# A change to a kernel

A Trainium2 kernel in raw Bass. Each change is traced through the code before it is run; then its result is given, and at the end why.

## The inputs

From the reference program:

~~~python
kernel_name = 'mk_adj_preln_d4_adj_r2_9343b9'
~~~

The reference program's inputs, by name, type and shape:

~~~text
x: float32 [32, 256, 512]
adj: float32 [256, 256]
L0_gnn_wq: float32 [256]
L0_gnn_wk: float32 [256]
L0_gnn_bm: float32 [256]
L1_gnn_W_lang: float32 [512, 512]
L1_gnn_W_grav: float32 [512, 512]
L1_gnn_W_V: float32 [512, 512]
L1_gnn_W_O: float32 [512, 512]
L1_gnn_gate_logit: float32 []
L1_gnn_log_sigma: float32 []
L2_gnn_bias: float32 [512]
L3_gnn_W_lang: float32 [512, 512]
L3_gnn_W_grav: float32 [512, 512]
L3_gnn_W_V: float32 [512, 512]
L3_gnn_W_O: float32 [512, 512]
L3_gnn_gate_logit: float32 []
L3_gnn_log_sigma: float32 []
~~~

## The kernel

This version passes the check below. Parts that the changes do not touch are left out, as marked.

~~~python
from contextlib import ExitStack
import concourse.bass as bass
from concourse import mybir
F32 = mybir.dt.float32
F16 = mybir.dt.float16
U32 = mybir.dt.uint32
ALU = mybir.AluOpType
ACT = mybir.ActivationFunctionType
AX_X = mybir.AxisListType.X
P = 128
DVE_STEPS, ACT_STEPS, POOL_STEPS = 23, 1, 1
LN_EPS = 1e-5
EPS = 1e-8
SLOPE = 0.01
H_SCALE = 256.0
W_TOP = 8.0
PT_SCALE = 0.5
E_SCALE = 16384.0
K_SCALE = 1024.0
ORDER = {
    "pe": """
        W0AD W0MR W0SQ0 W0SQ1 W0SQ2 W0SQ3 W1MR W1SQ0 W1SQ1 W1SQ2 b3G0 b3G1 W1SQ3 W2MR W2TU b3L0 b3L1 W3PR0 W3PR1
# ... lines 23 to 30 left out
        b3CG A0EH0 b3CL W4HI A0EV2 A0EH1 A0EV3 A0EH2 W5CO b3EG A0EH3 b3KL W5HI W6CO A0SR A0AT0 A0AT1 b3V0 b3V1
        b3KT W7CO A1T0 A1T1 A1G0 A1G1 b3ST W7HI B0H0 B0H1 B0AH0 A1L0 B0AH1 B0QK A1L1 B0UV B0EV0 B0EV1 A1CG B0EH0
        A1CL B0EV2 B0EH1 B0EV3 B0EH2 B0EH3 A1EG A1KL B0SR B0AT0 B0AT1 A1KT A1V0 A1V1 B1T0 B1T1 B1G0 B1G1 B1L0
        B1L1 A2H0 A2H1 B1CG B1CL B1EG B1KL A3T0 A3T1 B1V0 B1V1 B1KT A3G0 A3G1 A3L0 A3L1 B2H0 B2H1 A3CG A3CL A3EG
        A3V0 A3KL A3V1 A3KT B3T0 B3T1 B3G0 A3ST B3G1""",
    "dve": """
        W0MX A0BS0 A0BS1 A0ST A0N W0SC W0SQ b3G0 A0H0 W0AD W1MX W1SC A0H1 W0LO W2MX W2SC W1LO W3MX W3SC b3G1
        b3L0 A0AH0 A0QM W1FA W3LO A0Q b3L1 b3DG A0AH1 W4MX W4SC A0E0 A0E1 W4LO b3DL A0E2 A0E3 W5MX A0E4 b3RW
        b3RL W5SC A0SM b3BG W5LO b3K A0AT0 A0AT1 A0X0 A0X1 A1BS0 b3V0 b3V1 A1BS1 A1ST b3KT A1N b3Y0 b3Y1 W6MX
        A1T0 A1T1 B0BS0 B0BS1 B0ST W6SC W3FA W7LO B0N B0H0 B0H1 A1G0 A1G1 A1L0 B0QM B0AH0 B0Q A1L1 A1DG B0AH1
        B0E0 B0E1 A1DL B0E2 B0E3 B0E4 A1RW A1RL B0SM A1BG B0AT0 A1K B0AT1 B0X0 B0X1 B1BS0 B1BS1 A1V0 A1V1 B1ST
        A1KT B1N B1T0 B1T1 A1Y0 A1Y1 A2BS0 B1G0 A2BS1 B1G1 B1L0 A2ST A2N A2H0 A2H1 A2S0 B1L1 B1DG A3BS0 A2S1
        A3BS1 A3ST B1DL A3N B1RW B1RL B1BG B1K A3T0 A3T1 B1V0 B1KT B1V1 A3G0 A3G1 B1Y0 B2BS0 B1Y1 B2BS1 B2ST B2N
        B2H0 B2H1 A3L0 A3L1 A3DG B2S0 B2S1 B3BS0 B3BS1 B3ST A3DL B3N A3RW A3RL A3BG A3K A3V0 A3V1 A3KT B3T0 B3T1
        A3Y0 A3Y1""",
    "pool": """
        W0CO W0OF A0ST A0SE0 b3DL A0SE1 A1ST B0ST B0SE0 A1DL B0SE1 B1ST A2ST A2XB0 A2XB1 A3ST B1DL B2ST B2XB0
        B2XB1 B3ST A3DL""",
    "load": """
        W0C A0X W0M W1M W2M W3M B0X W4M W5M W6M W7M""",
}
class Signal:
    def __init__(self, ctx, nc, name, per, unit=1):
        self.sems = [ctx.enter_context(nc.semaphore(f"{name}_{'ab'[s]}")) for s in range(2)]
        self.per, self.unit = per, unit
    def __getitem__(self, slot):
        return self.sems[slot]
    def at(self, sample, n):
        return sample * (self.per * self.unit) + n * self.unit
class Chain(Signal):
    def __init__(self, ctx, nc, name, per):
        super().__init__(ctx, nc, name, per)
        self.n = [0, 0]
    def link(self, eng, ins, slot, sample):
        self.n[slot] += 1
        ins.then_inc(self[slot], 1)
        eng.wait_ge(self[slot], self.at(sample, self.n[slot]))
    def end_sample(self, slot):
        assert self.n[slot] == self.per, (self.n[slot], self.per)
        self.n[slot] = 0
def later(sample):
    return not isinstance(sample, int) or sample > 0
def build(nc, x, adj, wq, wk, bm, w_lang1, w_grav1, w_v1, w_o1, gate1, sigma1, bias2,
          w_lang3, w_grav3, w_v3, w_o3, gate3, sigma3, out):
    B, C, N = x.shape
    CT, NT, DT = C // P, N // P, N // P
    PAIRS = B // 2
    x_dram = x.rearrange("b (t p) n -> b p t n", p=P)
    out_dram = out.rearrange("b (t p) n -> b p t n", p=P)
    with ExitStack() as ctx:
        def sb(name, shape, dt=F32):
            return ctx.enter_context(nc.sbuf_tensor(name, shape, dt))
        def one(name):
            return ctx.enter_context(nc.semaphore(name))
        def signal(name, per, unit=1):
            return Signal(ctx, nc, name, per, unit)
# ... lines 87 to 91 left out
        adjT = [sb(f"adjT_{p}", [P, CT, C], F16) for p in "hl"]
        adj2 = [sb(f"adj2_{p}", [P, CT, C], F16) for p in "hl"]
        wqk_f = sb("wqk_f", [P, CT, 2])
        wqk = [sb(f"wqk_{p}", [P, CT, 2], F16) for p in "hl"]
        bm_col = sb("bm_col", [P, CT])
        bias_row = sb("bias_row", [P, N])
        weight = {}
        for layer in (1, 3):
            for name in ("lang", "grav", "vo"):
                weight[name, layer] = [sb(f"w_{name}{layer}_{p}", [P, DT, N], F16) for p in "hl"]
        MATS = ["adj", "qk", "lang1", "grav1", "vo1", "lang3", "grav3", "vo3"]
        SCALE_SETS = [["adj", "qk"], ["lang1"], ["grav1"], ["vo1"], ["lang3"], ["grav3"], ["vo3"]]
        scale = sb("scale", [P, len(MATS), 1])
# ... lines 105 to 107 left out
        scratch = sb("scratch", [P, 3, 2])
        def s_of(name):
            return scale[:, MATS.index(name), :]
        def i_of(name):
            return inv[:, MATS.index(name), :]
        qk_unscale = sb("qk_unscale", [P, 1])
        l0_unscale = sb("l0_unscale", [P, 1])
        l2_unscale = sb("l2_unscale", [P, 1])
        inv_gates = sb("inv_gates", [P, 2, 2])
        eps_gate = sb("eps_gate", [P, 2])
        norm_floor = sb("norm_floor", [P, 2])
        two_c = sb("two_c", [P, 2])
        v_unscale = sb("v_unscale", [P, 2])
        gl = sb("gl", [P, 4])
        small = sb("small", [P, 10])
        def both(name, shape, dt=F32):
            return [sb(f"{name}_{c}", shape, dt) for c in "ab"]
        def both2(name, shape):
            return [[sb(f"{name}{p}_{c}", shape, F16) for p in "hl"] for c in "ab"]
        xin = both("xin", [P, CT, N])
        xs = both("xs", [P, CT, N])
        t_ln = both("t_ln", [P, CT, N])
        xb = both("xb", [P, CT, N])
# ... lines 131 to 135 left out
        PT = both2("PT", [P, NT, C])
        qk = both("qk", [P, NT, 2])
        qm = both("qm", [P, 1])
        Q = both("Q", [P, 1])
# ... lines 140 to 146 left out
        E = both("E", [P, NT, N])
# ... lines 148 to 156 left out
        KT = [[e[:, CT, :].rearrange("p (t c) -> p t c", t=CT) for e in E16[s]] for s in range(2)]
        def tile_of(buf, n):
            return [buf[s][:, n, :].rearrange("p (t c) -> p t c", t=CT) for s in range(2)]
# ... lines 160 to 177 left out
        bank = [[ctx.enter_context(nc.psum_tensor(f"bank{b}_{c}", [P, 512], F32)) for b in range(4)]
                for c in "ab"]
        xin_landed = signal("xin_landed", 1, 16)
        x_stored = signal("x_stored", 1, 16)
        x1_done = signal("x1_done", 2)
        x2_done = signal("x2_done", 2)
        x4_done = signal("x4_done", 2)
        xb_done = signal("xb_done", 2)
        stats_done = signal("stats_done", 4)
        rstd_done = signal("rstd_done", 4)
        t_done = signal("t_done", 8)
        hh_done = signal("hh_done", 4)
        hl_done = signal("hl_done", 4)
        pt_done = signal("pt_done", 2)
# ... lines 192 to 249 left out
        LOADS = 16 * 9
        w_landed = [one(f"w_landed_{k}") for k in range(4)]
        c_landed = one("c_landed")
        consts_made = one("consts_made")
# ... lines 254 to 260 left out
        tile_ps = one("tile_ps")
        copied = one("copied")
        w_hi = one("w_hi")
        w_lo = one("w_lo")
        prep_exp = one("prep_exp")
        prep_chain = one("prep_chain")
        JOBS = []
        for layer, wl, wg, wo, wv in ((1, w_lang1, w_grav1, w_o1, w_v1), (3, w_lang3, w_grav3, w_o3, w_v3)):
            JOBS += [(wl, "square", f"lang{layer}"), (wg, "square", f"grav{layer}"), (wo, "keep", None),
                     (wv, "multiply", f"vo{layer}")]
        def splits(k):
            return DT * sum(how != "keep" for _, how, _ in JOBS[:k])
        def copies(k):
            return DT * k
        def set_of(name):
            return next(n for n, names in enumerate(SCALE_SETS) if name in names)
        def tile_bank(tile):
            return bank[1][tile % 3]
        def run(eng, name, steps):
            def write(i, slots):
                for step in ORDER[name].split():
                    if step[0] in slots:
                        number = int(step[-1]) if step[-1].isdigit() else 0
                        do = steps[step[2:].rstrip("0123456789")]
                        do(int(step[0] != "A"), i - (step[0] == "b"), int(step[1]), number)
            write(0, "WAB")
            with eng.Fori(1, PAIRS) as i:
                write(i, "bAB")
            write(PAIRS, "b")
        block = ctx.enter_context(nc.Block())
        @block.sync
        def _(sp):
            def load(s, j, layer, n):
                if later(j):
                    sp.wait_ge(x1_done[s], x1_done.at(j, 0))
                sp.dma_start(xin[s][:], x_dram[2 * j + s]).then_inc(xin_landed[s], 16)
            def load_small(s, j, layer, n):
                with nc.allow_non_contiguous_dma(reason="a few small vectors"):
                    sp.dma_start(adj_sb[:], adj.rearrange("(t p) m -> p t m", p=P)).then_inc(c_landed, 16)
                    sp.dma_start(wqk_f[:, :, 0], wq.rearrange("(t p) -> p t", p=P)).then_inc(c_landed, 16)
                    sp.dma_start(wqk_f[:, :, 1], wk.rearrange("(t p) -> p t", p=P)).then_inc(c_landed, 16)
                    sp.dma_start(bm_col[:], bm.rearrange("(t p) -> p t", p=P)).then_inc(c_landed, 16)
                    sp.dma_start(bias_row[:], bias2.partition_broadcast(P)).then_inc(c_landed, 16)
                    for k, a in enumerate((gate1, gate3, sigma1, sigma3)):
                        sp.dma_start(gl[:, k:k + 1], a.to_broadcast((P, 1))).then_inc(c_landed, 16)
            def load_matrix(s, j, job, n):
                if job >= 4:
                    sp.wait_ge(w_lo, splits(min(job - 3, 4)) if job < 6 else splits(4))
                w = JOBS[job][0].rearrange("(t p) n -> p t n", p=P)
                for half in range(2):
                    sp.dma_start(staging[job % 4][half], w[:, 2 * half:2 * half + 2, :]).then_inc(w_landed[job % 4], 16)
            run(sp, "load", {"X": load, "C": load_small, "M": load_matrix})
        @block.tensor
        def _(pe):
            HI_LO = ((0, 0), (0, 1), (1, 0))
            def terms(tiles, late):
                every = [(t, a, b) for t in range(tiles) for a, b in HI_LO]
                lo = [x for x in every if (late != "right" and x[1]) or (late != "left" and x[2])]
                return [x for x in every if x not in lo], lo
            def multiply(to, left, right, sums, start=False, stop=False, shared=False):
                for n, (t, a, b) in enumerate(sums):
                    mm = pe.matmul(to, left(a, t), right(b, t), start=start and n == 0,
                                   stop=stop and n == len(sums) - 1, skip_group_check=shared)
                return mm
# ... lines 325 to 344 left out
            def q_k_rows(s, j, layer, n):
                pe.wait_ge(qm_done[s], qm_done.at(j, 1))
                pe.transpose(bank[s][2][:, P:2 * P], qm[s][:, 0:1].to_broadcast((P, P)), ident[:])
                for nt in range(NT):
                    mm = pe.transpose(bank[s][3][:, nt * P:(nt + 1) * P],
                                      qk[s][:, nt, 1:2].to_broadcast((P, P)), ident[:])
                mm.then_inc(qmr_done[s], 1)
# ... lines 352 to 365 left out
            def sums(s, j, layer, n):
                pe.wait_ge(esum_done[s], esum_done.at(j, 1))
                for mt in range(NT):
                    mm = pe.matmul(bank[s][2][:, mt:mt + 1], esum[s][:, 0, mt * P:(mt + 1) * P], ones[:],
                                   start=True, stop=True)
                mm.then_inc(scol_done[s], 1)
            def sums_row(s, j, layer, n):
                pe.wait_ge(rs0_done[s], rs0_done.at(j, 1))
                for mt in range(NT):
                    mm = pe.transpose(bank[s][3][:, mt * P:(mt + 1) * P],
                                      rs0[s][:, mt:mt + 1].to_broadcast((P, P)), ident[:])
                mm.then_inc(rsr_done[s], 1)
            def turn(s, j, layer, n):
                for ct in range(CT):
                    pe.wait_ge(t_done[s], t_done.at(j, 2 * layer + ct + 1))
                    for dt in range(DT):
                        mm = pe.transpose(bank[s][dt // 2][:, (dt % 2) * C + ct * P:(dt % 2) * C + (ct + 1) * P],
                                          t_ln[s][:, ct, dt * P:(dt + 1) * P], ident[:])
                        if ct == CT - 1 and dt % 2 == 1:
                            mm.then_inc(hT_ps[s], 1)
# ... lines 386 to 436 left out
            def norm_rows(s, j, layer, n):
                pe.wait_ge(rsl_done[s], rsl_done.at(j, layer // 2 + 1))
                for mt in range(CT):
                    mm = pe.transpose(bank[s][0][:, mt * P:(mt + 1) * P],
                                      rsl[s][:, mt:mt + 1].to_broadcast((P, P)), ident[:])
                mm.then_inc(row_ps[s], 1)
# ... lines 443 to 455 left out
            def turn_k(s, j, layer, n):
                for nt in range(CT):
                    pe.wait_ge(K_done[s], K_done.at(j, CT * (layer // 2) + nt + 1))
                    for mt in range(CT):
                        mm = pe.transpose(bank[s][3][:, mt * C + nt * P:mt * C + (nt + 1) * P],
                                          Km[s][:, nt, mt * P:(mt + 1) * P], ident[:])
                mm.then_inc(kt_ps[s], 1)
# ... lines 463 to 470 left out
                for nt in range(CT):
                    mm = multiply(bank[s][nt][:], lambda a, mt: KT[s][a][:, mt, nt * P:(nt + 1) * P],
                                  lambda b, mt: vv[s][b][:, mt, :], terms_of, start=part == 0, stop=part == 1)
                    if part == 1:
                        mm.then_inc(y_ps[s], 1)
            def support(s, j, layer, n):
                pe.wait_ge(hh_done[s], hh_done.at(j, 4))
                hi, lo = terms(CT, "right")
                left = lambda mt: lambda a, nt: adj2[a][:, nt, mt * P:(mt + 1) * P]
                right = lambda b, nt: h[s][b][:, nt, :]
                for mt in range(CT):
                    multiply(bank[s][mt][:], left(mt), right, hi, start=True)
                pe.wait_ge(hl_done[s], hl_done.at(j, 4))
                for mt in range(CT):
                    multiply(bank[s][mt][:], left(mt), right, lo, stop=True).then_inc(y_ps[s], 1)
            def adj_turn(s, j, layer, n):
                pe.wait_ge(c_landed, LOADS)
                pe.wait_ge(consts_made, 4)
                for ct in range(CT):
                    for ot in range(CT):
                        mm = pe.transpose(bank[0][3][:, ct * C + ot * P:ct * C + (ot + 1) * P],
                                          adj_sb[:, ot, ct * P:(ct + 1) * P], ident[:])
                mm.then_inc(adj_turned, 1)
            def max_rows(s, j, k, n):
                pe.wait_ge(consts_made, 4)
                pe.wait_ge(max_found, k + 1)
                if k:
                    pe.wait_ge(scaled, k)
                for i, name in enumerate(SCALE_SETS[k]):
                    m = MATS.index(name)
                    mm = pe.transpose(bank[1][3][:, i * P:(i + 1) * P], abs_max[:, m:m + 1].to_broadcast((P, P)),
                                      ident[:])
                mm.then_inc(max_row, 1)
            def bank_free(tile):
                if tile >= 3:
                    pe.wait_ge(copied, tile - 2)
            def matrix_square(s, j, job, dt):
                pe.wait_ge(w_landed[job % 4], 32 * (job // 4 + 1))
                bank_free(job * DT + dt)
                for kt in range(DT):
                    w = staging[job % 4][kt // 2][:, kt % 2, :]
                    mm = pe.matmul(tile_bank(job * DT + dt)[:, 0:(DT - dt) * P], w[:, dt * P:(dt + 1) * P],
                                   w[:, dt * P:N], start=kt == 0, stop=kt == DT - 1)
                mm.then_inc(tile_ps, 1)
            def matrix_turn(s, j, job, n):
                pe.wait_ge(w_landed[job % 4], 32 * (job // 4 + 1))
                for dt in range(DT):
                    bank_free(job * DT + dt)
                    for et in range(DT):
                        mm = pe.transpose(tile_bank(job * DT + dt)[:, et * P:(et + 1) * P],
                                          staging[job % 4][et // 2][:, et % 2, dt * P:(dt + 1) * P], ident[:])
                    mm.then_inc(tile_ps, 1)
            def matrix_product(s, j, job, dt):
                pe.wait_ge(w_landed[job % 4], 32 * (job // 4 + 1))
                pe.wait_ge(copied, copies(job))
                bank_free(job * DT + dt)
                for kt in range(DT):
                    mm = pe.matmul(tile_bank(job * DT + dt)[:],
                                   staging[job % 4][kt // 2][:, kt % 2, dt * P:(dt + 1) * P],
                                   wo_t[kt], start=kt == 0, stop=kt == DT - 1)
                mm.then_inc(tile_ps, 1)
# ... lines 532 to 537 left out
        def _(act):
            def h_hi(s, j, layer, ct):
                act.wait_ge(t_done[s], t_done.at(j, 2 * layer + ct + 1))
                act.activation(h[s][0][:, ct, :], t_ln[s][:, ct, :], ACT.Relu).then_inc(hh_done[s], 1)
            def adj_h_hi(s, j, layer, b):
                act.wait_ge(pt_done[s], pt_done.at(j, b + 1))
                act.activation(PT[s][0][:, 2 * b:2 * b + 2, :], bank[s][b][:], ACT.Copy,
                               scale=PT_SCALE / H_SCALE).then_inc(pth_done[s], 1)
            def q_k(s, j, layer, n):
                act.wait_ge(qk_done[s], qk_done.at(j, 1))
                act.activation(qk[s][:], bank[s][2][:, 0:2 * NT], ACT.Copy,
                               scale=qk_unscale[:]).then_inc(qkc_done[s], 1)
            def u_v(s, j, layer, n):
                act.wait_ge(Q_done[s], Q_done.at(j, 1))
                act.activation(ea[s][:], qd[s][:], ACT.Exp)
                act.activation(eb[s][:], qd[s][:], ACT.Exp, scale=SLOPE)
                act.activation(r12[s][:, 0, :], bank[s][3][:], ACT.Relu, scale=-1.0, bias=nQ[s][:])
                act_chain.link(act, act.activation(r12[s][:, 1, :], bank[s][3][:], ACT.Relu, bias=Q[s][:]), s, j)
                act.activation(uv[s][:], r12[s][:], ACT.Exp, scale=SLOPE - 1.0).then_inc(uv_done[s], 1)
            def exp_v(s, j, layer, nt):
                if nt == 0:
                    act.wait_ge(uv_done[s], uv_done.at(j, 1))
                if nt > 1:
                    act.wait_ge(e_done[s], e_done.at(j, nt - 1))
                act.activation(tmp[s][:, nt % 2, :], uv[s][:, 1, :], ACT.Copy,
                               scale=eb[s][:, nt:nt + 1]).then_inc(ev_done[s], 1)
            def e_hi(s, j, layer, nt):
                act.wait_ge(e_done[s], e_done.at(j, nt + 1))
                act.activation(E16[s][0][:, nt, :], E[s][:, nt, :], ACT.Copy, scale=E_SCALE).then_inc(eh_done[s], 1)
            def sums_row(s, j, layer, n):
                act.wait_ge(rsr_done[s], rsr_done.at(j, 1))
                act.activation(rsx[s][:], bank[s][3][:], ACT.Copy).then_inc(rsx_done[s], 1)
            def attended(s, j, layer, ot):
                act.wait_ge(om_done[s], om_done.at(j, ot + 1))
                act.activation(orl[s][:, ot, :], orl[s][:, ot, :], ACT.Relu, scale=l0_unscale[:],
                               bias=bm_col[:, ot:ot + 1]).then_inc(orl_done[s], 1)
            def turned_hi(s, j, layer, b):
                act.wait_ge(hT_ps[s], hT_ps.at(j, 2 * (layer // 2) + b + 1))
                act.activation(hT[s][0][:, 2 * b:2 * b + 2, :], bank[s][b][:], ACT.Relu).then_inc(hTh_done[s], 1)
            def project_hi(which):
                def step(s, j, layer, half):
                    z, b0, k = (zg, 2, 0) if which == "grav" else (zl, 0, 2)
                    act.wait_ge(z_ps[s], z_ps.at(j, 4 * (layer // 2) + k + half + 1))
                    act.activation(z[s][0][:, 2 * half:2 * half + 2, :], bank[s][b0 + half][:], ACT.Copy,
                                   scale=1.0 / H_SCALE).then_inc(zh_done[s], 1)
                return step
            def grav_copy(s, j, layer, n):
                li = layer // 2
                act.wait_ge(dgg_done[s], dgg_done.at(j, li + 1))
                for nt in range(CT):
                    a = act.activation(Ag[s][:, nt, :], bank[s][2][:, nt * C:(nt + 1) * C], ACT.Identity,
                                       bias=dgg[s][:, nt:nt + 1])
                a.then_inc(ag_done[s], 1)
            def lang_copy(s, j, layer, n):
                act.wait_ge(gl_ps[s], gl_ps.at(j, layer // 2 + 1))
                act.activation(Al[s][:], bank[s][3][:], ACT.Copy).then_inc(al_done[s], 1)
            def gauss(s, j, layer, n):
                li = layer // 2
                act.wait_ge(gsum_ps[s], gsum_ps.at(j, li + 1))
                act.wait_ge(bg_done[s], bg_done.at(j, li + 1))
                for nt in range(CT):
                    a = act.activation(Eg[s][:, nt, :], bank[s][2][:, nt * C:(nt + 1) * C], ACT.Exp,
                                       scale=two_c[:, li:li + 1], bias=bg[s][:, nt:nt + 1])
                a.then_inc(eg_done[s], 1)
            def lang_normed(s, j, layer, n):
                act.wait_ge(rdl_done[s], rdl_done.at(j, layer // 2 + 1))
                for nt in range(CT):
                    a = act.activation(Kl[s][:, nt, :], Bl[s][:, nt, :], ACT.Copy, scale=rdeg[s][:, 0, nt:nt + 1])
                a.then_inc(kl_done[s], 1)
            def values_hi(s, j, layer, half):
                act.wait_ge(v_ps[s], v_ps.at(j, 2 * (layer // 2) + half + 1))
                act.activation(vv[s][0][:, half, :], bank[s][1 + half][:], ACT.Copy,
                               scale=1.0 / H_SCALE).then_inc(vh_done[s], 1)
            def k_hi(s, j, layer, n):
                act.wait_ge(kt_ps[s], kt_ps.at(j, layer // 2 + 1))
                act.activation(KT[s][0][:], bank[s][3][:], ACT.Copy).then_inc(kth_done[s], 1)
            def store(s, j, layer, n):
                act.wait_ge(x4_done[s], x4_done.at(j, 2))
                act.dma_start(out_dram[2 * j + s], xs[s][:]).then_inc(x_stored[s], 16)
                act_chain.end_sample(s)
            def gate_exp(s, j, layer, n):
                act.wait_ge(c_landed, LOADS)
                act.activation(small[:, 0:2], gl[:, 0:2], ACT.Exp, scale=-1.0).then_inc(prep_exp, 1)
                act.activation(small[:, 2:4], gl[:, 2:4], ACT.Exp).then_inc(prep_exp, 1)
            def adj_split_hi(s, j, layer, n):
                act.wait_ge(scaled, 1)
                act.activation(wqk[0][:], wqk_f[:], ACT.Copy, scale=s_of("qk")).then_inc(adj_hi, 1)
                act.wait_ge(adj_turned, 1)
                act.activation(adjT[0][:], bank[0][3][:], ACT.Copy, scale=s_of("adj")).then_inc(adj_hi, 1)
                act.wait_ge(squared, 2)
                act.activation(adj2[0][:], Kl[0][:], ACT.Copy).then_inc(adj_hi, 1)
# ... lines 629 to 646 left out
            def matrix_hi(s, j, job, n):
                how, name = JOBS[job][1:]
                act.wait_ge(scaled, set_of(name) + 1)
                act.wait_ge(copied, copies(job + 1))
                for dt in range(DT):
                    d0, src = (dt * P, square_f) if how == "square" else (0, product_f)
                    act.activation(weight[name[:-1], int(name[-1])][0][:, dt, d0:N], src[dt // 2][:, dt % 2, d0:N],
                                   ACT.Copy, scale=s_of(name)).then_inc(w_hi, 1)
# ... lines 655 to 661 left out
        def _(dve):
            def source(s, layer):
                return xin[s] if layer == 0 else xs[s]
            def statistics(s, j, layer, ct):
                if layer == 0:
                    dve.wait_ge(xin_landed[s], xin_landed.at(j, 1))
                elif layer != 3:
                    made = x1_done if layer == 1 else x2_done
                    dve.wait_ge(made[s], made.at(j, ct + 1))
                a = dve.bn_stats(stats[s][:, ct, :], source(s, layer)[:, ct, :])
                if ct == CT - 1:
                    dve_chain.link(dve, a, s, j)
            def mean_and_variance(s, j, layer, n):
                dve.tensor_copy(carry[s][:], stats[s][:, 0, 0:1])
                for ct in range(CT):
                    a = dve.bn_aggr(mv[s][:, ct, :], stats[s][:, ct, :])
                dve_chain.link(dve, a, s, j)
                dve.tensor_scalar(var_in[s][:], mv[s][:, :, 1], LN_EPS, 1.0 / (H_SCALE * H_SCALE),
                                  ALU.add, ALU.mult).then_inc(stats_done[s], 1)
            def normalise(s, j, layer, n):
                if layer == 0 and s == 1 and not later(j):
                    dve.wait_ge(w_lo, splits(len(JOBS)))
                dve.wait_ge(rstd_done[s], rstd_done.at(j, layer + 1))
                for ct in range(CT):
                    dve.tensor_scalar(t_ln[s][:, ct, :], source(s, layer)[:, ct, :], mv[s][:, ct, 0:1],
                                      rstd[s][:, ct:ct + 1], ALU.subtract, ALU.mult).then_inc(t_done[s], 1)
            def h_lo(s, j, layer, ct):
                dve.wait_ge(hh_done[s], hh_done.at(j, layer + ct + 1))
                dve.scalar_tensor_tensor(h[s][1][:, ct, :], t_ln[s][:, ct, :], 0.0, h[s][0][:, ct, :],
                                         ALU.max, ALU.subtract).then_inc(hl_done[s], 1)
            def adj_h_lo(s, j, layer, b):
                dve.wait_ge(pth_done[s], pth_done.at(j, b + 1))
                dve.scalar_tensor_tensor(PT[s][1][:, 2 * b:2 * b + 2, :], bank[s][b][:], PT_SCALE / H_SCALE,
                                         PT[s][0][:, 2 * b:2 * b + 2, :], ALU.mult, ALU.subtract).then_inc(ptl_done[s], 1)
            def q_max(s, j, layer, n):
                dve.wait_ge(qkc_done[s], qkc_done.at(j, 1))
                dve.tensor_reduce(qm[s][:], qk[s][:, :, 0], AX_X, ALU.max).then_inc(qm_done[s], 1)
            def q_less(s, j, layer, n):
                dve.wait_ge(qmr_done[s], qmr_done.at(j, 1))
                dve_chain.link(dve, dve.tensor_reduce(Q[s][:], bank[s][2][:, P:2 * P], AX_X, ALU.max), s, j)
                dve.tensor_scalar(nQ[s][:], Q[s][:], -1.0, None, ALU.mult)
                dve.tensor_scalar(qd[s][:], qk[s][:, :, 0], Q[s][:], None, ALU.subtract).then_inc(Q_done[s], 1)
            def exponentials(s, j, layer, nt):
                if nt < NT:
                    dve.wait_ge(ev_done[s], ev_done.at(j, nt + 1))
                    dve.scalar_tensor_tensor(E[s][:, nt, :], uv[s][:, 0, :], ea[s][:, nt:nt + 1],
                                             tmp[s][:, nt % 2, :], ALU.mult, ALU.max).then_inc(e_done[s], 1)
                if nt > 0:
                    dve.wait_ge(eh_done[s], eh_done.at(j, nt))
                    dve.scalar_tensor_tensor(E16[s][1][:, nt - 1, :], E[s][:, nt - 1, :], E_SCALE,
                                             E16[s][0][:, nt - 1, :], ALU.mult, ALU.subtract).then_inc(el_done[s], 1)
            def sums(s, j, layer, n):
                dve.wait_ge(scol_done[s], scol_done.at(j, 1))
                dve.reciprocal(rs0[s][:], bank[s][2][:, 0:NT]).then_inc(rs0_done[s], 1)
            def attended(s, j, layer, ot):
                dve.wait_ge(rsx_done[s], rsx_done.at(j, 1))
                dve.wait_ge(out_done[s], out_done.at(j, 1))
                dve.tensor_tensor(orl[s][:, ot, :], bank[s][ot][:], rsx[s][:], ALU.mult).then_inc(om_done[s], 1)
            def add_0(s, j, layer, ot):
                if later(j) and ot == 0:
                    dve.wait_ge(x_stored[s], x_stored.at(j, 0))
                dve.wait_ge(orl_done[s], orl_done.at(j, ot + 1))
                dve.tensor_tensor(xs[s][:, ot, :], orl[s][:, ot, :], xin[s][:, ot, :], ALU.add).then_inc(x1_done[s], 1)
            def turned_lo(s, j, layer, b):
                dve.wait_ge(hTh_done[s], hTh_done.at(j, 2 * (layer // 2) + b + 1))
                dve.scalar_tensor_tensor(hT[s][1][:, 2 * b:2 * b + 2, :], bank[s][b][:], 0.0,
                                         hT[s][0][:, 2 * b:2 * b + 2, :], ALU.max, ALU.subtract).then_inc(hTl_done[s], 1)
            def project_lo(which):
                def step(s, j, layer, half):
                    z, b0, k = (zg, 2, 0) if which == "grav" else (zl, 0, 2)
                    dve.wait_ge(zh_done[s], zh_done.at(j, 4 * (layer // 2) + k + half + 1))
                    dve.scalar_tensor_tensor(z[s][1][:, 2 * half:2 * half + 2, :], bank[s][b0 + half][:], 1.0 / H_SCALE,
                                             z[s][0][:, 2 * half:2 * half + 2, :],
                                             ALU.mult, ALU.subtract).then_inc(zlo_done[s], 1)
                return step
            def grav_norms(s, j, layer, n):
                li = layer // 2
                dve.wait_ge(gg_ps[s], gg_ps.at(j, li + 1))
                for nt in range(CT):
                    a = dve.scalar_tensor_tensor(diag[s][:, 0, nt, :], bank[s][2][:, nt * (C + P):nt * (C + P) + P],
                                                 -1.0, ident[:], ALU.mult, ALU.mult, accum_out=dgg[s][:, nt:nt + 1])
                a.then_inc(dgg_done[s], 1)
                dve.wait_ge(dgg_done[s], dgg_done.at(j, li + 1))
                dve.tensor_scalar(bg[s][:], dgg[s][:], two_c[:, li:li + 1], None, ALU.mult).then_inc(bg_done[s], 1)
            def lang_norms(s, j, layer, n):
                li = layer // 2
                dve.wait_ge(al_done[s], al_done.at(j, li + 1))
                for nt in range(CT):
                    a = dve.scalar_tensor_tensor(diag[s][:, 1, nt, :], Al[s][:, nt, nt * P:(nt + 1) * P],
                                                 2.0, ident[:], ALU.mult, ALU.mult, accum_out=dgl[s][:, nt:nt + 1])
                dve_chain.link(dve, a, s, j)
                dve.tensor_scalar(nrm[s][:], dgl[s][:], norm_floor[:, li:li + 1], None, ALU.max).then_inc(nrm_done[s], 1)
            def lang_rows(s, j, layer, n):
                li = layer // 2
                dve.wait_ge(row_ps[s], row_ps.at(j, li + 1))
                dve.scalar_tensor_tensor(floor_l[s][:], nrm[s][:], eps_gate[:, li:li + 1], rsl[s][:], ALU.mult, ALU.mult)
                dve.tensor_tensor(row_adj[s][:], adj_off[:], bank[s][0][:, 0:C].unsqueeze(1).to_broadcast((P, CT, C)),
                                  ALU.mult).then_inc(row_adj_done[s], 1)
            def lang_kernel(s, j, layer, n):
                li = layer // 2
                dve.wait_ge(lsum_ps[s], lsum_ps.at(j, li + 1))
                dve.wait_ge(row_adj_done[s], row_adj_done.at(j, li + 1))
                for nt in range(CT):
                    a = dve.scalar_tensor_tensor(Bl[s][:, nt, :], bank[s][3][:, nt * C:(nt + 1) * C], 0.0,
                                                 row_adj[s][:, nt, :], ALU.max, ALU.mult,
                                                 accum_out=deg[s][:, 0, nt:nt + 1])
                dve_chain.link(dve, a, s, j)
                dve_chain.link(dve, dve.scalar_tensor_tensor(deg[s][:, 0, :], deg[s][:, 0, :], inv_gates[:, li, 0:1],
                                                             floor_l[s][:], ALU.mult, ALU.max), s, j)
                dve.reciprocal(rdeg[s][:, 0, :], deg[s][:, 0, :]).then_inc(rdl_done[s], 1)
            def grav_kernel(s, j, layer, n):
                li = layer // 2
                dve.wait_ge(eg_done[s], eg_done.at(j, li + 1))
                for nt in range(CT):
                    a = dve.scalar_tensor_tensor(Bg[s][:, nt, :], Eg[s][:, nt, :], 1.0, adj_off[:, nt, :],
                                                 ALU.min, ALU.mult, accum_out=deg[s][:, 1, nt:nt + 1])
                dve_chain.link(dve, a, s, j)
                dve_chain.link(dve, dve.tensor_scalar(deg[s][:, 1, :], deg[s][:, 1, :], EPS, inv_gates[:, li, 1:2],
                                                      ALU.max, ALU.mult), s, j)
                dve_chain.link(dve, dve.reciprocal(rdeg[s][:, 1, :], deg[s][:, 1, :]), s, j)
            def mixture(s, j, layer, n):
                li = layer // 2
                dve.wait_ge(kl_done[s], kl_done.at(j, li + 1))
                for nt in range(CT):
                    a = dve.scalar_tensor_tensor(Km[s][:, nt, :], Bg[s][:, nt, :], rdeg[s][:, 1, nt:nt + 1],
                                                 Kl[s][:, nt, :], ALU.mult, ALU.add)
                    a.then_inc(K_done[s], 1)
            def values_lo(s, j, layer, half):
                dve.wait_ge(vh_done[s], vh_done.at(j, 2 * (layer // 2) + half + 1))
                dve.scalar_tensor_tensor(vv[s][1][:, half, :], bank[s][1 + half][:], 1.0 / H_SCALE, vv[s][0][:, half, :],
                                         ALU.mult, ALU.subtract).then_inc(vl_done[s], 1)
            def k_lo(s, j, layer, n):
                dve.wait_ge(kth_done[s], kth_done.at(j, layer // 2 + 1))
                dve.tensor_tensor(KT[s][1][:], bank[s][3][:].rearrange("p (t c) -> p t c", t=CT), KT[s][0][:],
                                  ALU.subtract).then_inc(ktl_done[s], 1)
            def add_1_3(s, j, layer, nt):
                li = layer // 2
                done = x2_done if layer == 1 else x4_done
                dve.wait_ge(y_ps[s], y_ps.at(j, (0 if layer == 1 else 4) + nt + 1))
                dve.scalar_tensor_tensor(xs[s][:, nt, :], bank[s][nt][:], v_unscale[:, li:li + 1], xs[s][:, nt, :],
                                         ALU.mult, ALU.add).then_inc(done[s], 1)
                if layer == 3 and nt == CT - 1:
                    dve_chain.end_sample(s)
            def add_2(s, j, layer, mt):
                dve.wait_ge(y_ps[s], y_ps.at(j, 2 + mt + 1))
                dve.wait_ge(xb_done[s], xb_done.at(j, mt + 1))
                dve_chain.link(dve, dve.scalar_tensor_tensor(xs[s][:, mt, :], bank[s][mt][:], l2_unscale[:],
                                                             xb[s][:, mt, :], ALU.mult, ALU.add), s, j)
            prep_steps = [0]
            def link(ins):
                prep_steps[0] += 1
                ins.then_inc(prep_chain, 1)
                dve.wait_ge(prep_chain, prep_steps[0])
            def find_max(s, j, k, n):
                names = SCALE_SETS[k]
                m0 = MATS.index(names[0])
                if k == 0:
# ... lines 819 to 821 left out
                    dve.tensor_reduce(abs_max[:, 1:2], wqk_f[:].rearrange("p t k -> p (t k)"), AX_X, ALU.max,
                                      apply_absolute_value=True).then_inc(max_found, 1)
                    return
                name = names[0]
# ... lines 826 to 832 left out
                dve.tensor_reduce(abs_max[:, m0:m0 + 1], part_max[:, m0, :], AX_X, ALU.max).then_inc(max_found, 1)
            def find_scale(s, j, k, n):
                m0, width = MATS.index(SCALE_SETS[k][0]), len(SCALE_SETS[k])
                a, b = scratch[:, 0, 0:width], scratch[:, 1, 0:width]
                dve.wait_ge(max_row, k + 1)
                rows = bank[1][3][:, 0:width * P].rearrange("p (m c) -> p m c", m=width)
                link(dve.tensor_reduce(a, rows, AX_X, ALU.max))
                link(dve.tensor_scalar(b.bitcast(U32), a.bitcast(U32), 0x7F800000, None, ALU.bitwise_and))
                link(dve.tensor_scalar(inv[:, m0:m0 + width, 0], b, 2.0 ** -100, 1.0 / W_TOP, ALU.max, ALU.mult))
                dve.reciprocal(scale[:, m0:m0 + width, 0], inv[:, m0:m0 + width, 0]).then_inc(scaled, 1)
                dve.wait_ge(scaled, k + 1)
            def adj_square(s, j, layer, n):
                dve.tensor_scalar(Bl[0][:], adj_sb[:], s_of("adj"), None, ALU.mult).then_inc(squared, 1)
                dve.wait_ge(squared, 1)
                dve.tensor_tensor(Kl[0][:], Bl[0][:], Bl[0][:], ALU.mult).then_inc(squared, 1)
                dve.tensor_scalar(qk_unscale[:], i_of("qk"), 1.0 / H_SCALE, None, ALU.mult)
                dve.tensor_scalar(l0_unscale[:], i_of("adj"), 1.0 / (PT_SCALE * E_SCALE), None, ALU.mult)
                dve.scalar_tensor_tensor(l2_unscale[:], i_of("adj"), 1.0 / H_SCALE, i_of("adj"), ALU.mult, ALU.mult)
            def adj_split_lo(s, j, layer, n):
                dve.wait_ge(adj_hi, 1)
                dve.scalar_tensor_tensor(wqk[1][:], wqk_f[:], s_of("qk"), wqk[0][:], ALU.mult,
                                         ALU.subtract).then_inc(adj_lo, 1)
                dve.wait_ge(adj_hi, 2)
                dve.scalar_tensor_tensor(adjT[1][:], bank[0][3][:].rearrange("p (t c) -> p t c", t=CT), s_of("adj"),
                                         adjT[0][:], ALU.mult, ALU.subtract).then_inc(adj_lo, 1)
                dve.wait_ge(adj_hi, 3)
                dve.wait_ge(squared, 2)
                dve.tensor_tensor(adj2[1][:], Kl[0][:], adj2[0][:], ALU.subtract)
            def matrix_lo(s, j, job, n):
                how, name = JOBS[job][1:]
                hi, lo = weight[name[:-1], int(name[-1])]
                for dt in range(DT):
                    dve.wait_ge(w_hi, splits(job) + dt + 1)
                    d0, src = (dt * P, square_f) if how == "square" else (0, product_f)
                    dve.scalar_tensor_tensor(lo[:, dt, d0:N], src[dt // 2][:, dt % 2, d0:N], s_of(name),
                                             hi[:, dt, d0:N], ALU.mult, ALU.subtract).then_inc(w_lo, 1)
            def factors(s, j, layer, n):
                li = layer // 2
                col = slice(li, li + 1)
                dve.wait_ge(consts_made, 5)
                dve.wait_ge(prep_exp, 2)
                dve.tensor_scalar(inv_gates[:, li, 0:1], small[:, col], 1.0, 1.0 / K_SCALE, ALU.add, ALU.mult)
                dve.tensor_scalar(eps_gate[:, col], small[:, col], 1.0, EPS / K_SCALE, ALU.add, ALU.mult)
                link(dve.tensor_scalar(small[:, 8:9], small[:, col], 1.0, None, ALU.add))
                link(dve.reciprocal(small[:, 9:10], small[:, 8:9]))
                link(dve.tensor_scalar(small[:, 8:9], small[:, 9:10], -K_SCALE, K_SCALE, ALU.mult, ALU.add))
                link(dve.tensor_scalar(small[:, 9:10], small[:, 8:9], 1e-30, None, ALU.max))
                dve.reciprocal(inv_gates[:, li, 1:2], small[:, 9:10])
                sigma = small[:, 2 + li:3 + li]
                link(dve.scalar_tensor_tensor(small[:, 6:7], sigma, 1.0, sigma, ALU.mult, ALU.mult))
                link(dve.reciprocal(small[:, 7:8], small[:, 6:7]))
                dve.scalar_tensor_tensor(two_c[:, col], i_of(f"grav{layer}"), 1.0 / H_SCALE, small[:, 7:8],
                                         ALU.mult, ALU.mult)
                dve.tensor_scalar(norm_floor[:, col], s_of(f"lang{layer}"), EPS * EPS * H_SCALE, None, ALU.mult)
                dve.tensor_scalar(v_unscale[:, col], i_of(f"vo{layer}"), 1.0 / K_SCALE, None, ALU.mult)
            run(dve, "dve", {"MX": find_max, "SC": find_scale, "SQ": adj_square, "AD": adj_split_lo, "LO": matrix_lo,
                             "FA": factors,
                             "BS": statistics, "ST": mean_and_variance, "N": normalise, "H": h_lo, "AH": adj_h_lo, "QM": q_max, "Q": q_less,
                             "E": exponentials, "SM": sums, "AT": attended, "X": add_0, "T": turned_lo,
                             "L": project_lo("lang"), "G": project_lo("grav"), "DL": lang_norms, "DG": grav_norms,
                             "RW": lang_rows, "RL": lang_kernel, "BG": grav_kernel, "K": mixture,
                             "V": values_lo, "KT": k_lo, "Y": add_1_3, "S": add_2})
        @block.gpsimd
        def _(pool):
            def deviations(s, j, layer, n):
                pool.wait_ge(stats_done[s], stats_done.at(j, layer + 1))
                pool.tensor_tensor(rstd[s][:], var_in[s][:], minus_half[:], ALU.pow).then_inc(rstd_done[s], 1)
            def add_bias(s, j, layer, ct):
                pool.tensor_tensor(xb[s][:, ct, :], xs[s][:, ct, :], bias_row[:], ALU.add).then_inc(xb_done[s], 1)
            def sum_e(s, j, layer, n):
                pool.wait_ge(e_done[s], e_done.at(j, 2 * n + 2))
                a = pool.tensor_tensor(esum[s][:, n, :], E[s][:, 2 * n, :], E[s][:, 2 * n + 1, :], ALU.add)
                if n == 1:
                    pool_chain.link(pool, a, s, j)
                    pool.tensor_tensor(esum[s][:, 0, :], esum[s][:, 0, :], esum[s][:, 1, :],
                                       ALU.add).then_inc(esum_done[s], 1)
            def inverse_norms(s, j, layer, n):
                pool.wait_ge(nrm_done[s], nrm_done.at(j, layer // 2 + 1))
                pool.tensor_tensor(rsl[s][:], nrm[s][:], minus_half[:], ALU.pow).then_inc(rsl_done[s], 1)
                if layer == 3:
                    pool_chain.end_sample(s)
            def constants(s, j, layer, n):
                pool.memset(ident[:], 0.0).then_inc(consts_made, 1)
                pool.memset(ones[:], 1.0).then_inc(consts_made, 1)
                pool.memset(minus_half[:], -0.5).then_inc(consts_made, 1)
                pool.wait_ge(consts_made, 3)
                pool.affine_select(out=ident[:], in_=ident[:], compare_op=ALU.not_equal, fill=1.0, base=0,
                                   pattern=[[-1, P]], channel_multiplier=1).then_inc(consts_made, 1)
            def off_diagonal(s, j, layer, n):
                pool.wait_ge(c_landed, LOADS)
                pool.affine_select(out=adj_off[:], in_=adj_sb[:], compare_op=ALU.not_equal, fill=0.0, base=0,
                                   pattern=[[P, CT], [-1, C]], channel_multiplier=1).then_inc(consts_made, 1)
            run(pool, "pool", {"CO": constants, "OF": off_diagonal,
                               "ST": deviations, "XB": add_bias, "SE": sum_e, "DL": inverse_norms})
_INS = ["x", "adj", "L0_gnn_wq", "L0_gnn_wk", "L0_gnn_bm",
        "L1_gnn_W_lang", "L1_gnn_W_grav", "L1_gnn_W_V", "L1_gnn_W_O", "L1_gnn_gate_logit", "L1_gnn_log_sigma",
        "L2_gnn_bias",
        "L3_gnn_W_lang", "L3_gnn_W_grav", "L3_gnn_W_V", "L3_gnn_W_O", "L3_gnn_gate_logit", "L3_gnn_log_sigma"]
def kernel(**inputs):
    import numpy as _np
# ... lines 933 to 937 left out
    for name in _INS:
# ... lines 939 to 942 left out
        args.append(nc.dram_tensor(f"in_{name}", a.shape, _mybir.dt.from_np(a.dtype), kind="ExternalInput").ap())
    shape = inputs["x"].shape
    out = nc.dram_tensor("out_0", shape, _mybir.dt.float32, kind="ExternalOutput").ap()
# ... lines 946 to 949 left out
~~~

## The check

Each version is built for the chip and then run in the instruction-level simulator with its race detector on. The run must end, and the outputs must be finite and agree with the reference within bounds. A version can fail by a data race, a semaphore race, a deadlock, NaN or inf, wrong values, a read of memory that it has not written, or a refusal by the build. The simulator fills memory that was never written with NaN and refuses most reads of bytes that still belong to an earlier tile.

## Change 1, to the kernel above

~~~diff
--- before.py
+++ after.py
@@ -3,6 +3,7 @@
 from concourse import mybir
 F32 = mybir.dt.float32
 F16 = mybir.dt.float16
+BF16 = mybir.dt.bfloat16
 U32 = mybir.dt.uint32
 ALU = mybir.AluOpType
 ACT = mybir.ActivationFunctionType
@@ -34,7 +35,7 @@
         B1L1 A2H0 A2H1 B1CG B1CL B1EG B1KL A3T0 A3T1 B1V0 B1V1 B1KT A3G0 A3G1 A3L0 A3L1 B2H0 B2H1 A3CG A3CL A3EG
         A3V0 A3KL A3V1 A3KT B3T0 B3T1 B3G0 A3ST B3G1""",
     "dve": """
-        W0MX A0BS0 A0BS1 A0ST A0N W0SC W0SQ b3G0 A0H0 W0AD W1MX W1SC A0H1 W0LO W2MX W2SC W1LO W3MX W3SC b3G1
+        W0MX A0BS0 A0BS1 A0ST A0N W0SC W0SQ W0BP b3G0 A0H0 W0AD W1MX W1SC A0H1 W0LO W2MX W2SC W1LO W3MX W3SC b3G1
         b3L0 A0AH0 A0QM W1FA W3LO A0Q b3L1 b3DG A0AH1 W4MX W4SC A0E0 A0E1 W4LO b3DL A0E2 A0E3 W5MX A0E4 b3RW
         b3RL W5SC A0SM b3BG W5LO b3K A0AT0 A0AT1 A0X0 A0X1 A1BS0 b3V0 b3V1 A1BS1 A1ST b3KT A1N b3Y0 b3Y1 W6MX
         A1T0 A1T1 B0BS0 B0BS1 B0ST W6SC W3FA W7LO B0N B0H0 B0H1 A1G0 A1G1 A1L0 B0QM B0AH0 B0Q A1L1 A1DG B0AH1
@@ -44,8 +45,8 @@
         B2H0 B2H1 A3L0 A3L1 A3DG B2S0 B2S1 B3BS0 B3BS1 B3ST A3DL B3N A3RW A3RL A3BG A3K A3V0 A3V1 A3KT B3T0 B3T1
         A3Y0 A3Y1""",
     "pool": """
-        W0CO W0OF A0ST A0SE0 b3DL A0SE1 A1ST B0ST B0SE0 A1DL B0SE1 B1ST A2ST A2XB0 A2XB1 A3ST B1DL B2ST B2XB0
-        B2XB1 B3ST A3DL""",
+        W0CO W0OF A0ST A0SE0 b3DL A0SE1 A1ST B0ST B0SE0 A1DL B0SE1 B1ST A2ST A3ST B1DL B2ST
+        B3ST A3DL""",
     "load": """
         W0C A0X W0M W1M W2M W3M B0X W4M W5M W6M W7M""",
 }
@@ -95,6 +96,8 @@
         wqk = [sb(f"wqk_{p}", [P, CT, 2], F16) for p in "hl"]
         bm_col = sb("bm_col", [P, CT])
         bias_row = sb("bias_row", [P, N])
+        bias3 = sb("bias3", [P, N], BF16)
+        pick3 = sb("pick3", [P, P], BF16)
         weight = {}
         for layer in (1, 3):
             for name in ("lang", "grav", "vo"):
@@ -113,6 +116,7 @@
         qk_unscale = sb("qk_unscale", [P, 1])
         l0_unscale = sb("l0_unscale", [P, 1])
         l2_unscale = sb("l2_unscale", [P, 1])
+        l2_scale = sb("l2_scale", [P, 1])
         inv_gates = sb("inv_gates", [P, 2, 2])
         eps_gate = sb("eps_gate", [P, 2])
         norm_floor = sb("norm_floor", [P, 2])
@@ -182,7 +186,6 @@
         x1_done = signal("x1_done", 2)
         x2_done = signal("x2_done", 2)
         x4_done = signal("x4_done", 2)
-        xb_done = signal("xb_done", 2)
         stats_done = signal("stats_done", 4)
         rstd_done = signal("rstd_done", 4)
         t_done = signal("t_done", 8)
@@ -264,6 +267,7 @@
         w_lo = one("w_lo")
         prep_exp = one("prep_exp")
         prep_chain = one("prep_chain")
+        bias_split = one("bias_split")
         JOBS = []
         for layer, wl, wg, wo, wv in ((1, w_lang1, w_grav1, w_o1, w_v1), (3, w_lang3, w_grav3, w_o3, w_v3)):
             JOBS += [(wl, "square", f"lang{layer}"), (wg, "square", f"grav{layer}"), (wo, "keep", None),
@@ -474,12 +478,17 @@
                     if part == 1:
                         mm.then_inc(y_ps[s], 1)
             def support(s, j, layer, n):
+                if not later(j):
+                    pe.wait_ge(bias_split, 1)
+                pe.wait_ge(x2_done[s], x2_done.at(j, 2))
+                for mt in range(CT):
+                    pe.matmul(bank[s][mt][:], pick3[:], bias3[:], start=True, stop=False)
                 pe.wait_ge(hh_done[s], hh_done.at(j, 4))
                 hi, lo = terms(CT, "right")
                 left = lambda mt: lambda a, nt: adj2[a][:, nt, mt * P:(mt + 1) * P]
                 right = lambda b, nt: h[s][b][:, nt, :]
                 for mt in range(CT):
-                    multiply(bank[s][mt][:], left(mt), right, hi, start=True)
+                    multiply(bank[s][mt][:], left(mt), right, hi)
                 pe.wait_ge(hl_done[s], hl_done.at(j, 4))
                 for mt in range(CT):
                     multiply(bank[s][mt][:], left(mt), right, lo, stop=True).then_inc(y_ps[s], 1)
@@ -804,9 +813,8 @@
                     dve_chain.end_sample(s)
             def add_2(s, j, layer, mt):
                 dve.wait_ge(y_ps[s], y_ps.at(j, 2 + mt + 1))
-                dve.wait_ge(xb_done[s], xb_done.at(j, mt + 1))
                 dve_chain.link(dve, dve.scalar_tensor_tensor(xs[s][:, mt, :], bank[s][mt][:], l2_unscale[:],
-                                                             xb[s][:, mt, :], ALU.mult, ALU.add), s, j)
+                                                             xs[s][:, mt, :], ALU.mult, ALU.add), s, j)
             prep_steps = [0]
             def link(ins):
                 prep_steps[0] += 1
@@ -848,6 +856,15 @@
                 dve.tensor_scalar(qk_unscale[:], i_of("qk"), 1.0 / H_SCALE, None, ALU.mult)
                 dve.tensor_scalar(l0_unscale[:], i_of("adj"), 1.0 / (PT_SCALE * E_SCALE), None, ALU.mult)
                 dve.scalar_tensor_tensor(l2_unscale[:], i_of("adj"), 1.0 / H_SCALE, i_of("adj"), ALU.mult, ALU.mult)
+                link(dve.scalar_tensor_tensor(l2_scale[:], s_of("adj"), H_SCALE, s_of("adj"), ALU.mult, ALU.mult))
+            def bias_parts(s, j, layer, n):
+                dve.wait_ge(consts_made, 8)
+                link(dve.tensor_scalar(bias_row[:], bias_row[:], l2_scale[:], None, ALU.mult))
+                link(dve.tensor_scalar(bias3[:], bias_row[:], 1.0, None, ALU.mult))
+                link(dve.tensor_tensor(bias_row[:], bias_row[:], bias3[:], ALU.subtract))
+                link(dve.tensor_scalar(bias3[64:P, :], bias_row[64:P, :], 1.0, None, ALU.mult))
+                link(dve.tensor_tensor(bias_row[64:P, :], bias_row[64:P, :], bias3[64:P, :], ALU.subtract))
+                dve.tensor_scalar(bias3[96:P, :], bias_row[96:P, :], 1.0, None, ALU.mult).then_inc(bias_split, 1)
             def adj_split_lo(s, j, layer, n):
                 dve.wait_ge(adj_hi, 1)
                 dve.scalar_tensor_tensor(wqk[1][:], wqk_f[:], s_of("qk"), wqk[0][:], ALU.mult,
@@ -869,7 +886,7 @@
             def factors(s, j, layer, n):
                 li = layer // 2
                 col = slice(li, li + 1)
-                dve.wait_ge(consts_made, 5)
+                dve.wait_ge(consts_made, 9)
                 dve.wait_ge(prep_exp, 2)
                 dve.tensor_scalar(inv_gates[:, li, 0:1], small[:, col], 1.0, 1.0 / K_SCALE, ALU.add, ALU.mult)
                 dve.tensor_scalar(eps_gate[:, col], small[:, col], 1.0, EPS / K_SCALE, ALU.add, ALU.mult)
@@ -885,7 +902,7 @@
                                          ALU.mult, ALU.mult)
                 dve.tensor_scalar(norm_floor[:, col], s_of(f"lang{layer}"), EPS * EPS * H_SCALE, None, ALU.mult)
                 dve.tensor_scalar(v_unscale[:, col], i_of(f"vo{layer}"), 1.0 / K_SCALE, None, ALU.mult)
-            run(dve, "dve", {"MX": find_max, "SC": find_scale, "SQ": adj_square, "AD": adj_split_lo, "LO": matrix_lo,
+            run(dve, "dve", {"MX": find_max, "SC": find_scale, "SQ": adj_square, "BP": bias_parts, "AD": adj_split_lo, "LO": matrix_lo,
                              "FA": factors,
                              "BS": statistics, "ST": mean_and_variance, "N": normalise, "H": h_lo, "AH": adj_h_lo, "QM": q_max, "Q": q_less,
                              "E": exponentials, "SM": sums, "AT": attended, "X": add_0, "T": turned_lo,
@@ -897,8 +914,6 @@
             def deviations(s, j, layer, n):
                 pool.wait_ge(stats_done[s], stats_done.at(j, layer + 1))
                 pool.tensor_tensor(rstd[s][:], var_in[s][:], minus_half[:], ALU.pow).then_inc(rstd_done[s], 1)
-            def add_bias(s, j, layer, ct):
-                pool.tensor_tensor(xb[s][:, ct, :], xs[s][:, ct, :], bias_row[:], ALU.add).then_inc(xb_done[s], 1)
             def sum_e(s, j, layer, n):
                 pool.wait_ge(e_done[s], e_done.at(j, 2 * n + 2))
                 a = pool.tensor_tensor(esum[s][:, n, :], E[s][:, 2 * n, :], E[s][:, 2 * n + 1, :], ALU.add)
@@ -918,12 +933,18 @@
                 pool.wait_ge(consts_made, 3)
                 pool.affine_select(out=ident[:], in_=ident[:], compare_op=ALU.not_equal, fill=1.0, base=0,
                                    pattern=[[-1, P]], channel_multiplier=1).then_inc(consts_made, 1)
+                pool.wait_ge(consts_made, 4)
+                pool.memset(pick3[:], 0.0).then_inc(consts_made, 1)
+                for n, row in enumerate((0, 64, 96)):
+                    pool.wait_ge(consts_made, 5 + n)
+                    pool.memset(pick3[row:row + 1, :], 1.0).then_inc(consts_made, 1)
             def off_diagonal(s, j, layer, n):
                 pool.wait_ge(c_landed, LOADS)
+                pool.wait_ge(consts_made, 8)
                 pool.affine_select(out=adj_off[:], in_=adj_sb[:], compare_op=ALU.not_equal, fill=0.0, base=0,
                                    pattern=[[P, CT], [-1, C]], channel_multiplier=1).then_inc(consts_made, 1)
             run(pool, "pool", {"CO": constants, "OF": off_diagonal,
-                               "ST": deviations, "XB": add_bias, "SE": sum_e, "DL": inverse_norms})
+                               "ST": deviations, "SE": sum_e, "DL": inverse_norms})
 _INS = ["x", "adj", "L0_gnn_wq", "L0_gnn_wk", "L0_gnn_bm",
         "L1_gnn_W_lang", "L1_gnn_W_grav", "L1_gnn_W_V", "L1_gnn_W_O", "L1_gnn_gate_logit", "L1_gnn_log_sigma",
         "L2_gnn_bias",
~~~

### Trace

1. The hunks in order.
 - A `BF16` name is added.
 - The DVE order gains `W0BP` after `W0SQ`.
 - The pool order loses `A2XB0 A2XB1 B2XB0 B2XB1`.
 - New SBUF tensors are `bias3` [P, N] BF16, `pick3` [P, P] BF16 and `l2_scale` [P, 1].
 - Signal `xb_done` goes; semaphore `bias_split` comes.
 - `support` waits for `bias_split` and `x2_done`, then opens banks 0 and 1 of the slot with a bias matmul. The `hi` sums lose `start=True`.
 - `add_2` drops the `xb_done` wait and reads `xs` in place of `xb`.
 - `adj_square` computes `l2_scale`, and `bias_parts` is new.
 - `factors` waits for `consts_made` 9 instead of 5.
 - Pool loses `add_bias`, `constants` builds `pick3`, and `off_diagonal` waits for 8.

2. Sizes. `bank` is [P, 512], and `KT` cuts a row of E16 (N elements) into CT blocks of C. Signals such as `x1_done` and `x2_done` with `per` 2 give CT = 2, so C = 256 and N = 512. The bias matmul has a [128, 128] stationary and a [128, 512] moving operand, both BF16 in SBUF. Its output is 512 fp32, exactly one bank. Growth is 1024 + 256 bytes plus one small column per partition; the full total cannot be formed from the printed lines.

3. `consts_made` by hand. Three memsets give 3, `pool.wait_ge(consts_made, 3)` passes, and `affine_select` on `ident` gives 4. Wait 4, memset `pick3` to 0, giving 5. In the loop, n=0 waits 5 and writes row 0 (6), n=1 waits 6 and writes row 64 (7), n=2 waits 7 and writes row 96 (8). `off_diagonal` waits 8 and gives 9. Can the PE's wait for 4 in `adj_turn` be met by a different increment? The fourth increment is issued only after the third is seen, and the fifth only after the fourth, so 4 always means `ident` is complete. Likewise 8 means `pick3` is complete.

4. The row memsets overlap the full memset. The Trainium skill's GPSIMD reference warns that consecutive Pool instructions do not hold the eight cores against each other. Here a wait on the producer's count stands before each one. Rows 0, 64 and 96 all start on a 32-partition boundary.

5. Does any reader of `adj_off` still believe 5 is enough? The printed wait in `factors` is now 9. `W1FA` precedes the first `A1RW` and `A1BG` in the DVE order, so `lang_rows` and `grav_kernel` are behind it. In `find_max` and `step` some lines are left out, and nothing is assumed of them.

6. Has `bias_row` landed when `bias_parts` scales it? `bias_parts` itself waits only for `consts_made` 8, which precedes Pool's `c_landed` wait. However, `W0SC` on DVE runs earlier and does `dve.wait_ge(max_row, k + 1)`. The PE increments `max_row` in `W0MR`, after `W0AD` has passed `pe.wait_ge(c_landed, LOADS)`. LOADS is 144, and nine small DMAs (adj, wq, wk, bm, bias, two gates, two sigmas) give 9 × 16 = 144. So all bytes are present.

7. `l2_scale` is produced through `link`, which increments `prep_chain` and waits for that count. Its inputs, `s_of("adj")`, are behind `dve.wait_ge(scaled, k + 1)`. The value is s·H·s, while `l2_unscale` is inv·(1/H)·inv. `find_scale` masks the exponent, so inv is a power of two and s its exact reciprocal. The product is 1.

8. `bias_parts` by partition, with b the scaled bias.
 - `bias3` = bf16(b) everywhere, then `bias_row` = b − bf16(b) = r1.
 - On partitions 64 to 127, `bias3` = bf16(r1) and `bias_row` = r2.
 - On 96 to 127, `bias3` = bf16(r2).

 Rows 0, 64 and 96 hold the first, second and third part. `pick3` has ones only in those rows, so each output row gets their sum, about 24 bits of b. Other rows are finite and multiplied by zero.

9. Each RAW or WAW pair in `bias_parts` is separated by a `link`. That is needed because the VectorE page of the Trainium skill says the DRAIN does not make a same-engine read-after-write safe. The last write carries `bias_split`. Both tensor inputs of each subtract start at the same partition (0,0 or 64,64), so no mixed-quadrant case arises. BF16 outputs are in SBUF, and these are elementwise ops without an accumulator.

10. Does the PE see `bias3` and `pick3` complete? For j = 0 in either slot `later(0)` is False and `pe.wait_ge(bias_split, 1)` is issued. DVE reached that increment only after `consts_made` 8, so `pick3` is covered too. In the `Fori` body `later` is True, but the same PE queue already passed the wait in `write(0, "WAB")`, and neither tensor is written again.

11. Are banks 0 and 1 free when the bias matmul clears them? Previously the start waited for `hh_done`. Their last content is layer 1's y. `add_1_3` reads `bank[s][nt]` and increments `x2_done`, nt = 0 and 1. The new wait is `x2_done.at(j, 2)`: 2 for j = 0, 4 for j = 1, 2(PAIRS−1)+2 for the last. It is met only when both reads have completed. For slot 1, the prep tiles in `bank[1][0..2]` are over, since `normalise` for B at layer 0 waits for `w_lo` at its full count.

12. Accumulation. The bias matmul has `start=True` over all 128 partitions and 512 columns. The `hi` matmuls follow with start False and stop False, and the `lo` set closes each bank with `stop=True`. The PSUM page of the Trainium skill says `first_mm` clears the bits of that bank × the written quadrants, so bank 1's start leaves bank 0 alone. Every element of both banks has its bit set before the `hi` terms add. BF16 and F16 operands never meet inside one matmul; both deliver fp32 to PSUM.

13. Deadlock? `hh_done` 4 already requires layer 2 `t_done`, hence `statistics` at layer 2, hence `x2_done` 2. The new PE wait is implied by the old one and cannot close a cycle. `bias_parts` waits on Pool's first step, which needs nothing from DVE. `W0BP` parses to `BP`, present in the table.

14. `add_2` now reads `xs` that DVE wrote in `add_1_3`. Is that read ordered? `statistics` at layer 2 executed `dve.wait_ge(made[s], made.at(j, ct + 1))` with `x2_done`, both counts, on the same queue. Overwriting `xs` comes after `y_ps`, which depends on `t_done` from `normalise`, so its last reader is finished. Output and second input are the same slice, elementwise. Afterwards the `link` guards `statistics` at layer 3. The count of 23 chain links per sample is unchanged.

15. Waits removed with `add_bias`: only `xb_done`, paired with Pool's read of `xs` and `bias_row`. Both Pool reads are gone, so neither `bias_row` scaling nor `xs` overwriting conflicts with Pool. Other Pool results still reach DVE by `rstd_done`, by `rsl_done` through `row_ps`, and by `esum_done` through `scol_done`. No printed line reads `xb` by that name, or `xb_done`.

16. Values. The old result was xs + bias + acc·unscale; the new one is xs + (acc + bias·scale)·unscale. With scale·unscale = 1 these agree to fp32 rounding.

17. Weighing. No fault was found in the printed lines. The riskiest new access is the early `start=True` matmul into `bank[s][0]` and `bank[s][1]`, closed by `pe.wait_ge(x2_done[s], x2_done.at(j, 2))`. Next is the first read of `pick3` and `bias3`, closed by `bias_split`. What remains is the unformed space total and the lines left out. The forecast is a pass.

Verdict before the run: it passes the check (chance of passing: 88 in 100).

### Result

The version passed the check. It also gave the right result on a Trainium2 chip.

## Why change 1 passed

A near version failed with a data race:

~~~text
RaceCondition: Serialization hazard (Pool instruction with Q7 core 0 writing SBUF partitions 96-111 then Pool instruction with Q7 core 6 writing SBUF partitions 96-111): the earlier instruction is Pool instruction #13 and engine Pool is only synchronized with Pool instructions through #12 when the current instruction issues; two Q7 cores both reading, or both writing, the same 16 SBUF partitions at the same time can corrupt data and hang the Pool engine (seen on trn2 hardware). Make the Pool engine wait for the earlier instruction's completion before it issues the current one.
Earlier instruction:
[cut]
~~~

From that version to this one:

~~~diff
--- before.py
+++ after.py
@@ -941,4 +941,5 @@
             def off_diagonal(s, j, layer, n):
                 pool.wait_ge(c_landed, LOADS)
+                pool.wait_ge(consts_made, 8)
                 pool.affine_select(out=adj_off[:], in_=adj_sb[:], compare_op=ALU.not_equal, fill=0.0, base=0,
                                    pattern=[[P, CT], [-1, C]], channel_multiplier=1).then_inc(consts_made, 1)
~~~

The easiest place to break was Pool's new `pool.memset(pick3[row:row + 1, :], 1.0)` with `row` 96. Cores are counted from the operand's start partition, so core 0 does that write. The next Pool instruction is the `affine_select` into `adj_off`, which starts at partition 0, so core 6 serves partitions 96-111. The buffers differ, but two cores are on the same 16 partitions. The line that orders them is `pool.wait_ge(consts_made, 8)` in `off_diagonal`: the eighth increment is the row 96 memset's own completion.

The near version lacks only that line. Its Pool had last waited for 7 in the loop, which covers the row 64 memset. `pool.wait_ge(c_landed, LOADS)` concerns DMAs and says nothing about a memset. The message fits: core 0, then core 6, partitions 96-111, synchronized only through #12. Instruction #13 is likely the row 96 memset and the later one the `affine_select`; the cut text does not name them.

Inside `constants`, `pool.wait_ge(consts_made, 5 + n)` does the same work between the full memset and each row memset. The rule comes from the message. The Trainium skill's GPSIMD reference supplies that consecutive Pool instructions are no barrier between cores.

The trace in hindsight. The forecast was right. Step 4 came nearest: it noted that "a wait on the producer's count stands before each one", which covers the row memsets. It did not count cores from the start partition, and it stopped before the `affine_select`. Step 3 recorded that `off_diagonal` waits for 8, but tied 8 only to `pick3` being complete. Step 17 ranked the early `start=True` matmul first, so the access that the near run shows failing was never named as a risk. Steps 10 to 14 soundly close the PE and DVE accesses. The result settles the space total left open in step 2 and the doubt over left-out lines in steps 5 and 17; the chip run also gave the right result.

To carry over. When a Pool instruction whose operand starts above partition 0 is added, map Q7 cores from each operand's start partition and check that a wait or an explicit drain on Pool covers its completion before the next Pool instruction that puts another core on the same 16 partitions, both reading or both writing, even in a different buffer.
